# A change to a kernel

A Trainium2 kernel in raw Bass. Each change is traced through the code before it is run; then its result is given, and at the end why.

## The inputs

From the reference program:

~~~python
kernel_name = 'mk_gnn_preln_d4_gnn_r16_9e0f8b'
~~~

The reference program's inputs, by name, type and shape:

~~~text
x: float32 [6250, 96]
src: int32 [100000]
dst: int32 [100000]
L0_gnn_qW: float32 [96, 96]
L0_gnn_kW: float32 [96, 96]
L0_gnn_vW: float32 [96, 96]
L1_gnn_W: float32 [96, 96]
L1_gnn_b: float32 [96]
L3_gnn_W1: float32 [96, 96]
L3_gnn_b1: float32 [96]
L3_gnn_W2: float32 [96, 96]
L3_gnn_b2: float32 [96]
~~~

## The kernel

This version passes the check below. Parts that the changes do not touch are left out, as marked.

~~~python
from contextlib import ExitStack, contextmanager
import concourse.bass as bass
from concourse import mybir
ALU = mybir.AluOpType
ACT = mybir.ActivationFunctionType
AX = mybir.AxisListType
F32, F16, BF16, F8 = mybir.dt.float32, mybir.dt.float16, mybir.dt.bfloat16, mybir.dt.float8e4
I32, U8 = mybir.dt.int32, mybir.dt.uint8
P = 128
NODES, EDGES, D, HEADS = 6250, 100000, 96, 4
DH = D // HEADS
TILES = -(-NODES // P)
LAST = NODES - (TILES - 1) * P
GROUP = 2 * P
GROUPS = -(-NODES // GROUP)
WIDE = GROUPS * GROUP
PAIRS = (TILES + 1) // 2
BTILES = 2 * PAIRS
RUN = 36
CAP = P * RUN
SCAN = 125
COLS = EDGES // SCAN
CHUNK = 5
CHUNKS = GROUPS // CHUNK
AV = D + HEADS + 1
RING = 7
BODIES = TILES // RING
PANEL = TILES * P
LO = 2048.0
SCALE = 64.0
EXACT = 16.0
EPS_LN, EPS_ATT, EPS_MSG = 1e-5, 1e-8, 1e-7
STEPS, ALPHA, BETA = 10, 0.1, 0.9
THETA = BETA ** STEPS + ALPHA * sum(BETA ** i for i in range(STEPS))
class Sig:
    def __init__(self, ctx, nc, name):
        self.sem = ctx.enter_context(nc.semaphore(name))
        self.count = 0
        self.frames = []
    def now(self, more=0):
        value = self.count + more
        for i, per in self.frames:
            if per:
                value = i * per + value
        return self, value
    def by(self, ins, n=1):
        ins.then_inc(self.sem, n)
        self.count += n
        return self.now()
def wait(eng, *tokens):
    for sig, value in tokens:
        if not isinstance(value, int) or value > 0:
            eng.wait_ge(sig.sem, value)
def settle(eng, spare):
    eng.sem_inc(spare.sem, 1)
class Net:
    def __init__(self, nc, ctx):
        self.nc = nc
        self.v, self.a, self.pe, self.pool, self.sp = nc.vector, nc.scalar, nc.tensor, nc.gpsimd, nc.sync
        self.sigs = []
        def sig(name):
            self.sigs.append((name, Sig(ctx, nc, name)))
            return self.sigs[-1][1]
        self.sv, self.sa, self.se, self.sg = sig("sv"), sig("sa"), sig("se"), sig("sg")
        self.ld = sig("ld")
        self.eg = sig("eg")
        self.kv = [sig("kv0"), sig("kv1")]
        self.row = sig("row")
        self.spare = Sig(ctx, nc, "spare")
        self.used = sig("used")
        self.free = sig("free")
        self.done = sig("done")
        self.ring = [sig(f"ring{r}") for r in range(RING)]
        for s, start in ((self.se, 1), (self.used, RING - 1), (self.free, RING),
                         (self.done, RING)):
            self.pe.sem_inc(s.sem, start)
            s.count = start
    def buf(self, ctx, name, shape, dt):
        return ctx.enter_context(self.nc.sbuf_tensor(name, shape, dt))
    def bank(self, ctx, name, dt=F32):
        return ctx.enter_context(self.nc.psum_tensor(name, [P, 2048 // mybir.dt.size(dt)], dt))
    def V(self, ins):
        return self.sv.by(ins)
    def A(self, ins):
        return self.sa.by(ins)
    def E(self, ins):
        return self.se.by(ins)
    def G(self, ins):
        return self.sg.by(ins)
    def meet(self, *engines):
        own = [(self.v, self.sv), (self.a, self.sa), (self.pe, self.se), (self.pool, self.sg)]
        for e in engines:
            for _, s in own:
                wait(e, s.now())
    @contextmanager
    def loop(self, trips, **per):
        start = {n: s.count for n, s in self.sigs}
        if self.se.frames:
            for e in (self.v, self.a, self.pe, self.pool, self.sp):
                settle(e, self.spare)
        with self.nc.Fori(0, trips) as i:
            for n, s in self.sigs:
                s.frames.append((i, per.get(n, 0)))
            yield i
        found = {n: s.count - start[n] for n, s in self.sigs if s.count != start[n]}
        if found != per:
            raise ValueError(f"increments in one pass: {found}")
        for n, s in self.sigs:
            s.frames.pop()
            s.count = start[n] + trips * per.get(n, 0)
def over(ap, n):
    return ap.unsqueeze(2).to_broadcast([ap.shape[0], ap.shape[1], n])
def under(ap, n):
    return ap.unsqueeze(1).to_broadcast([ap.shape[0], n, ap.shape[1]])
def layernorm_relu(n, s):
    v, a = n.v, n.a
# ... lines 117 to 132 left out
def inv_sqrt(n, y, x, t):
    wait(n.a, t)
    t = n.A(n.a.sqrt(y[:], x[:]))
    wait(n.v, t)
    return n.V(n.v.reciprocal(y[:], y[:]))
def linear(n, s, name, src, w, cols, bias, finish, **per):
    a, pe = n.a, n.pe
    rows_in = D + 1 if bias else D
    n.meet(n.v, a, pe, n.pool)
    with ExitStack() as ctx:
        tr = [n.bank(ctx, f"{name}_tr{i}") for i in range(2)]
        mm = [n.bank(ctx, f"{name}_mm{i}") for i in range(4)]
        def stage(i):
            n.A(a.activation(s.stage[:], src[:, bass.ds(RING * i, RING), :], ACT.Copy))
        def body(i, more):
            wait(pe, n.sa.now(), n.sv.now())
            before = n.se.now()
            moved = []
# ... lines 151 to 159 left out
            for j in range(RING):
# ... lines 161 to 164 left out
                o = mm[j % 4][:, 0:cols]
                t = n.E(pe.matmul(o, s.aT[0:rows_in, j * P:(j + 1) * P], w[0:rows_in, 0:cols], start=True, stop=True))
                ends.append(finish(i, j, o, t))
        stage(0)
        with n.loop(BODIES - 1, **per) as i:
            body(i, True)
        body(BODIES - 1, False)
    n.meet(n.v, a, pe, n.pool)
def load_edges(n, s, src_in, dst_in):
    v, pe, sp = n.v, n.pe, n.sp
    with ExitStack() as ctx:
# ... lines 176 to 178 left out
        first_f = n.buf(ctx, "first_f", [1, GROUPS], F32)
        first = n.buf(ctx, "first", [1, GROUPS], I32)
        pc = n.bank(ctx, "pc")
        sp.dma_start(dall[:], dst_in.rearrange("(p e) -> p e", p=SCAN)).then_inc(n.eg.sem, 16)
        n.eg.count += 16
        wait(v, n.eg.now())
        for g in range(GROUPS):
# ... lines 186 to 188 left out
        wait(pe, t)
        t = n.E(pe.matmul(pc[0:1, 0:GROUPS], s.ones[0:SCAN, 0:1], below[:], start=True, stop=True))
        wait(v, t)
        t = n.V(v.tensor_scalar(first_f[:], pc[0:1, 0:GROUPS], float(EDGES - CAP), None, ALU.min))
        wait(v, t)
        t = n.V(v.tensor_copy(first[:], first_f[:]))
        wait(sp, t)
        for g in range(GROUPS):
            at = sp.value_load(first[0:1, g:g + 1], min_val=0, max_val=EDGES - CAP)
            for buf_, arr in ((s.es, src_in), (s.ed, dst_in)):
                sp.dma_start(buf_[:, g, :], arr[bass.ds(at, CAP)].rearrange("(p r) -> p r", p=P)).then_inc(n.eg.sem, 16)
        n.eg.count += 32 * GROUPS
    return n.eg.now()
def bucket_edges(n, s):
    v, a, pe, pool = n.v, n.a, n.pe, n.pool
    with ExitStack() as ctx:
# ... lines 205 to 220 left out
        t = n.G(pool.iota(base[:], [[GROUP, GROUPS]], base=0, channel_multiplier=0,
                          allow_small_or_imprecise_dtypes=True))
        wait(v, t)
        t = n.V(v.memset(keep[:], 1.0))
# ... lines 225 to 241 left out
        flat = "p k r -> p (k r)"
        def count(g, k):
            of_g = bass.ds(g, 1)
            n.meet(pool)
            wait(v, n.sv.now(), n.sg.now(), n.sa.now(-1))
            t = n.V(v.tensor_tensor(bt[k][:, :, 1:RUN + 1], over(s.count1[:, 0:TILES], RUN),
                                    under(tile1[:, of_g, :].rearrange("p g r -> p (g r)"), TILES), ALU.is_equal))
# ... lines 249 to 258 left out
        def place(g, k, t_vals, t_before, later=1):
            wait(v, t_before, n.sv.now(), n.se.now(-later))
            t = n.V(v.tensor_tensor_scan(seen[:].rearrange(flat), keep[:].rearrange(flat), bt[k][:].rearrange(flat), 0.0,
                                         ALU.mult, ALU.add))
            wait(v, t)
            t = n.V(v.tensor_tensor(prod[:], seen[:, :, 1:RUN + 1], bt[k][:, :, 1:RUN + 1], ALU.mult))
            wait(v, t)
            t = n.V(v.tensor_reduce(rank[:], prod[:].rearrange("p k r -> p r k"), AX.X, ALU.add))
            wait(v, t)
            for r in range(RUN):
                t = n.V(v.tensor_scalar(onerank[:, r, :], s.count1[:, 0:P], rank[:, r:r + 1], None, ALU.is_equal))
                if r == 0:
                    wait(pe, t_vals, n.sa.now(-later))
                wait(pe, t)
                te = n.E(pe.matmul(po[:, 0:2 * TILES], onerank[:, r, :], vals[k][:, r, :, :].rearrange("p i k -> p (i k)"),
                                   start=r == 0, stop=r == RUN - 1))
            wait(a, te)
            n.A(a.activation(s.slots[:, :, 0:TILES, bass.ds(g, 1)],
                             po[:, 0:2 * TILES].rearrange("p (i k) -> p i k", i=2).unsqueeze(3), ACT.Copy))
        count(0, 0)
        with n.loop((GROUPS - 1) // 2, sv=2 * (4 + RUN), sg=4, se=2 * (1 + RUN), sa=4) as i:
            was = n.sg.now(), n.sa.now()
            now = count(2 * i + 1, 1)
            place(2 * i, 0, *was)
            count(2 * i + 2, 0)
            place(2 * i + 1, 1, *now)
        place(GROUPS - 1, 0, n.sg.now(), n.sa.now(), later=0)
        n.meet(v, a, pe, pool)
        t = n.V(v.tensor_scalar(base[:], base[:], -1.0, None, ALU.add))
        wait(v, t)
        n.V(v.scalar_tensor_tensor(s.idx[:], s.slots[:, 1, :, :], 1.0,
                                   under(base[:], BTILES), ALU.max, ALU.add))
        t = n.V(v.tensor_scalar(s.slotmax[:], s.slots[:, 0, :, :].rearrange("p k g -> p (k g)"), 0.5, None,
                                ALU.is_gt, ALU.add, accum_out=s.full[:]))
        wait(pe, t)
        t = n.E(pe.matmul(pc[0:1, 0:1], s.ones[:, 0:1], s.full[:], start=True, stop=True))
        wait(v, t)
        n.V(v.tensor_copy(s.filled[:], pc[0:1, 0:1]))
        n.meet(v, a, pe, pool)
def attention_and_adjacency(n, s, ctx):
    nc, v, a, pe, pool, sp = n.nc, n.v, n.a, n.pe, n.pool, n.sp
    CP = 2 * CHUNKS
    UP = GROUPS // 2 + 1
    HOT32 = 5
    class Stage:
        def __init__(self, name, per):
            self.sem, self.per = ctx.enter_context(nc.semaphore(name)), per
            pe.sem_inc(self.sem, per)
        def at(self, pair, e):
            return self, pair * self.per + (e + 1 + self.per)
        def by(self, ins):
            ins.then_inc(self.sem, 1)
    hot, turned, copied, wide = (Stage(f"at_{x}", CP) for x in ("hot", "turned", "copied", "wide"))
    queried, scored, clipped, exped = (Stage(f"at_{x}", CP) for x in ("queried", "scored", "clipped", "exped"))
    weighted, summed = Stage("at_weighted", CP), Stage("at_summed", CP)
    q_in, normed, stored = Stage("at_q_in", 2), Stage("at_normed", 2), Stage("at_stored", 2)
    built_c, built_t, out_c, out_t = (Stage(f"at_{x}", 2 * UP) for x in ("built_c", "built_t", "out_c", "out_t"))
    ix = [n.buf(ctx, f"ix{i}", [P, GROUPS], I32) for i in range(2)]
    sd = [n.buf(ctx, f"sd{i}", [P, 2, GROUPS], F32) for i in range(2)]
    q3 = [n.buf(ctx, f"q3_{i}", [P, 3, D], BF16) for i in range(2)]
    kv = [n.buf(ctx, f"kv_{i}", [P, GROUPS, 2 * D], F32) for i in range(2)]
    row = [n.buf(ctx, f"row_{i}", [P, WIDE], F8) for i in range(2)]
    col = [n.buf(ctx, f"col_{i}", [P, 2 * GROUPS, P], F8) for i in range(2)]
    hs = [n.buf(ctx, f"hs{i}", [P, CHUNK, P], BF16) for i in range(2)]
    hd = [n.buf(ctx, f"hd{i}", [P, CHUNK, GROUP], BF16) for i in range(2)]
    hsT = [n.buf(ctx, f"hsT{i}", [P, CHUNK, P], BF16) for i in range(2)]
    hs32 = [n.buf(ctx, f"hs32_{i}", [P, CHUNK, P], F32) for i in range(HOT32)]
    qk = [n.buf(ctx, f"qk{i}", [P, CHUNK * D], F32) for i in range(2)]
    sc = [n.buf(ctx, f"sc{i}", [P, CHUNK * HEADS], F32) for i in range(2)]
    wv = [n.buf(ctx, f"wv{i}", [P, CHUNK, AV], F32) for i in range(2)]
    rden = [n.buf(ctx, f"rden{i}", [P, HEADS], F32) for i in range(2)]
    most = n.buf(ctx, "most", [P, 2 * UP], F32)
    pt = n.bank(ctx, "pt", BF16)
    pq = [n.bank(ctx, f"pq{i}") for i in range(2)]
    pr = n.bank(ctx, "pr")
    pa = [n.bank(ctx, f"pa{i}") for i in range(4)]
    def gather(X, b):
        wait(pool, weighted.at(X, CHUNKS * (b + 1) - 1 - CP))
        t = n.G(pool.tensor_copy(ix[b][:], s.idx[:, 2 * X + b, :]))
        wait(pool, t)
        settle(pool, n.spare)
        for g in range(GROUPS):
            pool.indirect_dma_start(kv[b][:, g, :], None, s.kv_d, bass.IndirectOffsetOnAxis(
                ap=ix[b][:, g:g + 1], axis=0)).then_inc(n.kv[b].sem, 16)
    def store(X, b):
        for t in (out_c.at(X, UP * (b + 1) - 1), out_t.at(X, UP * (b + 1) - 1)):
            wait(sp, t)
            settle(sp, n.spare)
        sp.dma_start(s.c_d[2 * X + b, :, :], row[b][:].bitcast(U8)).then_inc(n.row.sem, 16)
        sp.dma_start(s.t_d[2 * X + b, :, :], col[b][:].bitcast(U8).rearrange("p m e -> p (m e)")).then_inc(n.row.sem, 16)
        wait(sp, (n.row, X * 64 + 32 * (b + 1)))
        sp.sem_inc(stored.sem, 1)
    def units(e):
        g1 = (e % CHUNKS + 1) * CHUNK
        return [(g // 2 + UP * (e // CHUNKS), g - g % 2, g % 2 + 1)
                for g in range(g1 - CHUNK, g1) if g % 2 == 1 or g == GROUPS - 1]
    def one_hots(X, e):
        b, k, g0 = e // CHUNKS, e % 2, (e % CHUNKS) * CHUNK
        if g0 == 0:
            wait(v, hot.at(X, e - 1))
            t = n.V(v.tensor_copy(sd[b][:], s.slots[:, :, 2 * X + b, :]))
            wait(v, t)
        wait(v, queried.at(X, e - 2), wide.at(X, e - 2))
        for g in range(CHUNK):
            v.tensor_scalar(hs[k][:, g, :], s.count1[:, 0:P], sd[b][:, 0, g0 + g:g0 + g + 1], None, ALU.is_equal)
            t = v.tensor_scalar(hd[k][:, g, :], s.count1[:], sd[b][:, 1, g0 + g:g0 + g + 1], None, ALU.is_equal)
        hot.by(t)
    def turn(X, e):
        wait(pe, hot.at(X, e), copied.at(X, e - 1))
        for g in range(CHUNK):
            t = pe.transpose(pt[:, g * P:(g + 1) * P], hs[e % 2][:, g, :], s.identb[:])
        turned.by(t)
    def copy_turned(X, e):
        wait(a, turned.at(X, e), queried.at(X, e - 2))
        copied.by(a.activation(hsT[e % 2][:].rearrange("p g e -> p (g e)"), pt[:, 0:CHUNK * P], ACT.Copy))
    def copy_wide(X, e):
        wait(a, hot.at(X, e), summed.at(X, e - HOT32))
        wide.by(a.activation(hs32[e % HOT32][:], hs[e % 2][:], ACT.Copy))
    def copy_q(X, b):
        wait(a, queried.at(X, CHUNKS * (b + 1) - 1 - CP))
        q_in.by(a.activation(q3[b][:], s.q3[:, 2 * X + b, :, :], ACT.Copy))
    def query(X, e):
        b, k = e // CHUNKS, e % 2
        wait(pe, copied.at(X, e), scored.at(X, e - 2))
        if e % CHUNKS == 0:
            wait(pe, q_in.at(X, b))
        for g in range(CHUNK):
            for part in range(3):
                t = pe.matmul(pq[k][:, g * D:(g + 1) * D], hsT[k][:, g, :], q3[b][:, part, :],
                              start=part == 0, stop=part == 2)
        queried.by(t)
    def build(X, e):
        k, b, g0 = e % 2, e // CHUNKS, (e % CHUNKS) * CHUNK
        for g in range(CHUNK):
            at = g0 + g
            u, half = at // 2 + UP * b, at % 2
            last = half == 1 or at == GROUPS - 1
            bc, bt = pa[2 * (u % 2)], pa[2 * (u % 2) + 1]
            if half == 0:
                wait(pe, out_c.at(X, u - 2), out_t.at(X, u - 2))
            t = pe.matmul(bc[:, half * GROUP:(half + 1) * GROUP], hs[k][:, g, :], hd[k][:, g, :], start=True, stop=True)
            if last:
                built_c.by(t)
            for m in range(2):
                t = pe.matmul(bt[:, half * GROUP + m * P:half * GROUP + (m + 1) * P],
                              hd[k][:, g, m * P:(m + 1) * P], hs[k][:, g, :], start=True, stop=True)
            if last:
                built_t.by(t)
    def evacuate_c(X, e):
        b = e // CHUNKS
        if e % CHUNKS == 0:
            wait(v, stored.at(X, b - 2))
        for u, g, count in units(e):
            wait(v, built_c.at(X, u), out_c.at(X, u - 1))
            settle(v, n.spare)
            out_c.by(v.tensor_scalar(row[b][:, g * GROUP:(g + count) * GROUP], pa[2 * (u % 2)][:, 0:count * GROUP],
                                     0.0, most[:, u:u + 1], ALU.add, ALU.max, accum_out=most[:, u:u + 1],
                                     saturate=False))
    def evacuate_t(X, e):
        b = e // CHUNKS
        if e % CHUNKS == 0:
            wait(a, stored.at(X, b - 2))
        for u, g, count in units(e):
            wait(a, built_t.at(X, u))
            settle(a, n.spare)
            out_t.by(a.activation(col[b][:, 2 * g:2 * (g + count), :].rearrange("p m e -> p (m e)"),
                                  pa[2 * (u % 2) + 1][:, 0:count * GROUP], ACT.Copy, saturate=False))
    def score(X, e):
        b, k, g0 = e // CHUNKS, e % 2, (e % CHUNKS) * CHUNK
        if g0 == 0:
            wait(v, (n.kv[b], X * (16 * GROUPS) + 16 * GROUPS))
        wait(v, queried.at(X, e), clipped.at(X, e - 2), exped.at(X, e - 2))
        scored.by(v.tensor_tensor(qk[k][:].rearrange("p (g d) -> p g d", d=D),
                                  pq[k][:, 0:CHUNK * D].rearrange("p (g d) -> p g d", d=D),
                                  kv[b][:, g0:g0 + CHUNK, 0:D], ALU.mult))
        wait(v, scored.at(X, e))
        t = n.V(v.tensor_reduce(sc[k][:], qk[k][:].rearrange("p (h d) -> p h d", d=DH), AX.X, ALU.add))
        wait(v, t)
        clipped.by(v.tensor_scalar(sc[k][:], sc[k][:], 10.0, -10.0, ALU.min, ALU.max))
    def exponent(X, e):
        k = e % 2
        wait(a, clipped.at(X, e), summed.at(X, e - 2))
        exped.by(a.activation(wv[k][:, :, D:D + HEADS], sc[k][:].rearrange("p (g h) -> p g h", h=HEADS), ACT.Exp))
    def weigh(X, e):
        b, k, g0 = e // CHUNKS, e % 2, (e % CHUNKS) * CHUNK
        wait(v, exped.at(X, e))
        weighted.by(v.tensor_tensor(
            wv[k][:, :, 0:D].rearrange("p g (h d) -> p g h d", d=DH),
            kv[b][:, g0:g0 + CHUNK, D:2 * D].rearrange("p g (h d) -> p g h d", d=DH),
            wv[k][:, :, D:D + HEADS].unsqueeze(3).to_broadcast([P, CHUNK, HEADS, DH]), ALU.mult))
    def total(X, e):
        b, k, g0 = e // CHUNKS, e % 2, (e % CHUNKS) * CHUNK
        wait(pe, weighted.at(X, e), wide.at(X, e))
        if g0 == 0:
            wait(pe, normed.at(X, b - 1))
        for g in range(CHUNK):
            t = pe.matmul(pr[:, 0:AV], hs32[e % HOT32][:, g, :], wv[k][:, g, :],
                          start=g0 + g == 0, stop=g0 + g == GROUPS - 1)
        summed.by(t)
    def normalize(X, e):
        b = e // CHUNKS
        wait(v, summed.at(X, e), normed.at(X, b - 2))
        t = n.V(v.tensor_scalar(rden[b][:], pr[:, D:D + HEADS], EPS_ATT, None, ALU.add))
        wait(v, t)
        t = n.V(v.reciprocal(rden[b][:], rden[b][:]))
        wait(v, t)
        n.V(v.tensor_tensor(s.R[:, 2 * X + b, :].rearrange("p (h d) -> p h d", d=DH),
                            pr[:, 0:D].rearrange("p (h d) -> p h d", d=DH), over(rden[b][:], DH), ALU.mult))
        wait(v, n.sv.now())
        normed.by(v.tensor_copy(s.odeg[:, bass.ds(2 * X + b, 1)], pr[:, AV - 1:AV]))
    def step(X, c, first=False):
        def behind(stages, lag):
            e = c - lag
            if e < 0 and not first:
                for f in stages:
                    f(X - 1, e + CP)
            elif 0 <= e < CP:
                for f in stages:
                    f(X, e)
        behind([one_hots], 0)
        behind([evacuate_c, evacuate_t], 1)
        if (c - 4) % CP in (CHUNKS - 1, CP - 1):
            behind([normalize], 4)
        if c % CP in (0, CHUNKS - 2) and c < CP:
            copy_q(X, int(c > 0))
        behind([turn, copy_turned], 0)
        behind([query], 1)
        behind([build], 0)
        behind([score, exponent], 2)
        behind([copy_wide], 0)
        behind([weigh, total], 3)
        if c % CHUNKS == 0:
            behind([lambda x, e: store(x, e // CHUNKS)], 1)
    n.meet(v, a, pe, pool)
    for i in range(2):
        n.V(v.memset(wv[i][:, :, AV - 1:AV], 1.0))
    n.V(v.memset(most[:], 0.0))
    n.meet(v, a, pe, pool)
    LAG = 4
    for b in range(2):
        gather(0, b)
    for c in range(LAG):
        step(0, c, first=True)
    with n.loop(PAIRS - 1, sv=18, sg=2) as i:
        for b in range(2):
            gather(i + 1, b)
        for c in range(LAG, CP):
            step(i, c, first=True)
        for c in range(LAG):
            step(i + 1, c)
    for c in range(LAG, CP + LAG):
        step(PAIRS - 1, c, first=True)
    n.row.count += 64 * PAIRS
    for sig in n.kv:
        sig.count += 16 * GROUPS * PAIRS
    n.meet(v, a, pe, pool, sp)
    for e in (v, a, pe, pool, sp):
        wait(e, (n.row, 64 * PAIRS), normed.at(PAIRS - 1, 1), out_t.at(PAIRS - 1, 2 * UP - 1))
    t = n.V(v.tensor_reduce(s.most[:], most[:], AX.X, ALU.max))
    n.meet(v, a, pe, pool, sp)
def aggregate(n, s, ps, panels, U, cols, finish):
    pe, sp = n.pe, n.sp
    mat = s.t_d if panels else s.c_d
    if not panels:
        wait(sp, n.done.now())
    def body(i):
        used0, free0, done0 = n.used.now(), n.free.now(), n.done.now()
        for r in range(RING):
            if panels or r == RING - 1:
                wait(sp, (n.done, done0[1] + (r + 1) - RING))
            else:
                wait(sp, (n.used, used0[1] + (r + 1) - (RING - 1)))
            settle(sp, n.spare)
            slot = s.ring[:, r, :]
            if panels:
                src = mat[RING * i + r, :, 0:PANEL]
                n.ring[r].by(sp.dma_start(slot, src), 16)
            else:
                src = mat[r * RING:(r + 1) * RING, :, bass.ds(i * (RING * P), RING * P)].rearrange("t p e -> p t e")
                n.ring[r].by(sp.dma_start(slot.rearrange("p (t e) -> p t e", t=RING), src), 16)
        w8 = s.ring[:].bitcast(F8)
        if panels:
            for r in range(RING):
                wait(pe, n.ring[r].now(), (n.free, free0[1] + (r + 1) - RING))
                settle(pe, n.spare)
                w = w8[:, r, :].rearrange("p (k e) -> p k e", e=P)
                for k in range(TILES):
                    t = pe.matmul(ps[r][:, 0:cols], w[:, k, :], U[:, k, 0:cols], start=k == 0, stop=k == TILES - 1)
                t = n.done.by(t)
                finish(i, r, ps[r], t)
        else:
            ends = []
            for r in range(RING):
                wait(pe, n.ring[r].now())
                settle(pe, n.spare)
                w = w8[:, r, :].rearrange("p (t j e) -> p t j e", t=RING, j=RING)
                for q in range(RING):
                    for j in range(RING):
                        if r == 0 and q == 0:
                            wait(pe, (n.free, free0[1] + (j + 1) - RING))
                            settle(pe, n.spare)
                        t = pe.matmul(ps[j][:, 0:cols], w[:, q, j, :], U[:, r * RING + q, 0:cols],
                                      start=r == q == 0, stop=r == q == RING - 1)
                        if r == q == RING - 1:
                            ends.append(n.done.by(t))
                if r < RING - 1:
                    n.used.by(t)
            for j in range(RING):
                finish(i, j, ps[j], ends[j])
    return body
def split16(n, src, U, at, t):
    v, a = n.v, n.a
    hi = U[:, :, at:at + D]
    wait(a, t)
    t = n.A(a.activation(hi, src, ACT.Copy))
    wait(v, t)
    t = n.V(v.tensor_tensor(src, src, hi, ALU.subtract))
    wait(a, t)
    return n.A(a.activation(U[:, :, at + D:at + 2 * D], src, ACT.Copy, scale=LO))
def softmax_dense(n, s, ps):
    v, a = n.v, n.a
    t_h = layernorm_relu(n, s)
    with ExitStack() as ctx:
        cols = 4 * D + 1
        U = n.buf(ctx, "u1", [P, TILES, cols], F16)
# ... lines 584 to 586 left out
        Y = n.buf(ctx, "y1", [P, TILES, D], F32)
# ... lines 588 to 594 left out
        def finish(i, j, p_, t):
            tile = bass.ds(RING * i + j, 1)
            sums = p_[:, 0:4 * D].rearrange("p (w h d) -> p w h d", w=2, h=2)
            wait(a, t)
# ... lines 599 to 613 left out
        n.meet(v, a, n.pe)
        body = aggregate(n, s, ps, False, U, cols, finish)
        with n.loop(BODIES, used=RING - 1, free=RING, done=RING, sv=7 * RING, sa=RING,
                    **{f"ring{r}": 16 for r in range(RING)}) as i:
            n.meet(v, a)
# ... lines 619 to 634 left out
def appnp_end(n, s, u):
    v = n.v
    rc = s.col[1]
    t = n.V(v.reciprocal(rc[:], rc[:]))
    wait(v, t)
    t = n.V(v.scalar_tensor_tensor(s.T, u, 1.0 / (SCALE * THETA), over(rc[:], D), ALU.mult, ALU.mult))
    wait(v, t)
    n.V(v.tensor_tensor(s.X[:], s.X[:], s.T, ALU.add))
    n.meet(v, n.a, n.pe, n.pool)
def appnp_dense(n, s, ps):
# ... lines 645 to 647 left out
    with ExitStack() as ctx:
        Ua = n.buf(ctx, "u2a", [P, TILES, 2 * D], F16)
        Ub = n.buf(ctx, "u2b", [P, TILES, 2 * D], F16)
        UF = n.buf(ctx, "u2f", [P, TILES, D], F32)
# ... lines 652 to 656 left out
        def finish_into(Un):
            def finish(i, j, p_, t):
                tile = bass.ds(RING * i + j, 1)
                wait(a, t)
                t = n.A(a.activation(lo[j][:], p_[:, D:2 * D], ACT.Copy, scale=1.0 / LO))
# ... lines 662 to 674 left out
            return finish
        per = dict(free=RING, done=RING, sv=2 * RING, sa=4 * RING,
                   **{f"ring{r}": 16 for r in range(RING)})
        with n.loop(STEPS // 2, **{k: 2 * BODIES * c for k, c in per.items()}):
            for U, Un in ((Ua, Ub), (Ub, Ua)):
                n.meet(pe)
                body = aggregate(n, s, ps, True, U, 2 * D, finish_into(Un))
                with n.loop(BODIES, **per) as i:
                    n.meet(v, a)
                    body(i)
        n.meet(v, a, pe, n.pool)
        appnp_end(n, s, UF[:])
def gcn_begin(n, s):
    v = n.v
    t_h = layernorm_relu(n, s)
    deg, dinv, g = s.col
    wait(v, t_h)
    t = n.V(v.tensor_scalar(deg[:], s.ideg[:], 1.0, None, ALU.add))
    t = inv_sqrt(n, dinv, deg, t)
    wait(v, t)
    n.V(v.tensor_scalar(g[:], dinv[:], 1.0 / SCALE, None, ALU.mult))
def gcn_dense(n, s, ps):
# ... lines 697 to 700 left out
    with ExitStack() as ctx:
        U = n.buf(ctx, "u3", [P, TILES, 3 * D], F16)
        UD = n.buf(ctx, "ud3", [P, TILES, D], F32)
# ... lines 704 to 709 left out
        def close(i, j, t, scale):
            tile = bass.ds(RING * i + j, 1)
            wait(v, t)
            t = n.V(v.tensor_tensor(z[j][:], z[j][:], UD[:, tile, :].rearrange("p a d -> p (a d)"), ALU.add))
            wait(v, t)
            n.V(v.tensor_scalar(s.T[:, tile, :].rearrange("p a d -> p (a d)"), z[j][:], scale[:, tile], None, ALU.mult))
        def finish1(i, j, p_, t):
            wait(a, t)
            t = n.A(a.activation(lo[j][:], p_[:, D:2 * D], ACT.Copy, scale=1.0 / LO))
            wait(v, t)
            t = n.free.by(v.tensor_tensor(z[j][:], lo[j][:], p_[:, 0:D], ALU.add))
            close(i, j, t, g)
        n.meet(v, a, pe)
        body = aggregate(n, s, ps, False, U, 2 * D, finish1)
        with n.loop(BODIES, sv=2 * RING, sa=RING, **ring_per) as i:
            n.meet(v, a)
            body(i)
        n.meet(v, a, pe, n.pool)
def gcn_second_dense(n, s, ps):
# ... lines 729 to 731 left out
    with ExitStack() as ctx:
        U = n.buf(ctx, "u4", [P, TILES, 3 * D], BF16)
        UD = n.buf(ctx, "ud4", [P, TILES, D], F32)
# ... lines 735 to 746 left out
        def finish(i, j, p_, t):
            tile = bass.ds(RING * i + j, 1)
            wait(a, t)
            t = n.A(a.activation(lo[j][:], p_[:, 2 * D:3 * D], ACT.Copy))
            wait(v, t)
            t = n.V(v.tensor_tensor(z[j][:], lo[j][:], p_[:, D:2 * D], ALU.add))
            wait(v, t)
            t = n.free.by(v.tensor_tensor(z[j][:], z[j][:], p_[:, 0:D], ALU.add))
            wait(v, t)
            t = n.V(v.tensor_tensor(z[j][:], z[j][:], UD[:, tile, :].rearrange("p a d -> p (a d)"), ALU.add))
            wait(v, t)
            n.V(v.tensor_scalar(s.T[:, tile, :].rearrange("p a d -> p (a d)"), z[j][:], dinv[:, tile], None, ALU.mult))
        n.meet(v, a, pe)
        body = aggregate(n, s, ps, False, U, 3 * D, finish)
        with n.loop(BODIES, sv=3 * RING, sa=RING, **ring_per) as i:
            n.meet(v, a)
            body(i)
# ... lines 764 to 766 left out
def add_to_x(n, s):
    def finish(i, j, p_, t):
        x = s.X[:, bass.ds(RING * i + j, 1), :].rearrange("p a d -> p (a d)")
        wait(n.v, t)
        return n.V(n.v.tensor_tensor(x, p_, x, ALU.add))
    return finish
def relu_to_h(n, s):
    def finish(i, j, p_, t):
        wait(n.a, t)
        return n.A(n.a.activation(s.H[:, bass.ds(RING * i + j, 1), :].rearrange("p a d -> p (a d)"), p_, ACT.Relu))
    return finish
def relu_add_to_x(n, s):
    def finish(i, j, p_, t):
        x = s.X[:, bass.ds(RING * i + j, 1), :].rearrange("p a d -> p (a d)")
        wait(n.v, t)
        return n.V(n.v.scalar_tensor_tensor(x, p_, 0.0, x, ALU.max, ALU.add))
    return finish
def keep_tile(n, into):
    def finish(i, j, p_, t):
        wait(n.v, t)
        return n.V(n.v.tensor_copy(into[:, bass.ds(RING * i + j, 1), :].rearrange("p a d -> p (a d)"), p_))
    return finish
def split_q(n, s, q):
    half = TILES // 2
    parts = [slice(0, half), slice(half, TILES)]
    at = [n.sv.now()] * 2
    for part in range(3):
        for h, tiles in enumerate(parts):
            wait(n.a, at[h])
            at[h] = n.A(n.a.activation(s.q3[:, tiles, part, :], q[:, tiles, :], ACT.Copy))
        for h, tiles in enumerate(parts):
            if part < 2:
                wait(n.v, at[h])
                at[h] = n.V(n.v.tensor_tensor(q[:, tiles, :], q[:, tiles, :], s.q3[:, tiles, part, :], ALU.subtract))
def gnn(nc, x_in, src_in, dst_in, qw, kw, vw, w1, b1, w31, b31, w32, b32, out):
    with ExitStack() as top:
# ... lines 803 to 805 left out
        s.kv_d = nc.dram_tensor("kv_rows", [NODES, 2 * D], F32).ap()
        s.c_d = nc.dram_tensor("adjacency", [BTILES, P, WIDE], U8).ap()
        s.t_d = nc.dram_tensor("adjacency_t", [BTILES, P, WIDE], U8).ap()
        s.X = n.buf(top, "X", [P, TILES, D], F32)
        s.H = n.buf(top, "H", [P, TILES, D], F32)
        s.R = n.buf(top, "T", [P, BTILES, D], F32)
# ... lines 812 to 829 left out
        for i, w in enumerate((qw, kw, vw)):
            sp.dma_start(wq[:, i * D:(i + 1) * D], w).then_inc(n.ld.sem, 16)
        for b_, w, bias in zip(wl, (w1, w31, w32), (b1, b31, b32)):
            sp.dma_start(b_[0:D, :], w).then_inc(n.ld.sem, 16)
            sp.dma_start(b_[D:D + 1, :], bias.rearrange("(a n) -> a n", a=1)).then_inc(n.ld.sem, 16)
        sp.dma_start(s.X[:, 0:TILES - 1, :],
                     x_in[0:NODES - LAST, :].rearrange("(k p) f -> p k f", p=P)).then_inc(n.ld.sem, 16)
        wait(sp, t)
        sp.dma_start(s.X[0:LAST, TILES - 1, :], x_in[NODES - LAST:NODES, :]).then_inc(n.ld.sem, 16)
        n.ld.count += 16 * 11
        t_loaded = n.ld.now()
        n.G(pool.memset(s.ones[:], 1.0))
        n.G(pool.memset(s.ident[:], 0.0))
        t = n.G(pool.iota(s.count1[:], [[1, GROUP]], base=1, channel_multiplier=0,
                          allow_small_or_imprecise_dtypes=True))
        wait(pool, t)
        n.G(pool.affine_select(out=s.ident[:], in_=s.ident[:], compare_op=ALU.not_equal, fill=1.0, base=0,
# ... lines 847 to 854 left out
        with ExitStack() as ctx:
            s.q3 = n.buf(ctx, "q3", [P, BTILES, 3, D], BF16)
            s.slots = n.buf(ctx, "slots", [P, 2, BTILES, GROUPS], F32)
            s.idx = n.buf(ctx, "idx", [P, BTILES, GROUPS], I32)
            s.slotmax = n.buf(ctx, "slotmax", [P, BTILES * GROUPS], BF16)
            with ExitStack() as c2:
# ... lines 861 to 869 left out
                with ExitStack() as c3:
                    qkv = n.buf(c3, "qkv", [P, TILES, 3 * D], F32)
                    linear(n, s, "qkv", s.H, wq, 3 * D, False, keep_tile(n, qkv), sv=RING, sa=3, se=2 * RING)
                    wait(sp, n.sv.now())
                    sp.dma_start(s.kv_d[0:NODES - LAST, :].rearrange("(k p) f -> p k f", p=P),
                                 qkv[:, 0:TILES - 1, D:3 * D]).then_inc(n.ld.sem, 16)
                    sp.dma_start(s.kv_d[NODES - LAST:NODES, :], qkv[0:LAST, TILES - 1, D:3 * D]).then_inc(n.ld.sem, 16)
                    n.ld.count += 32
                    split_q(n, s, qkv[:, :, 0:D])
                    for e in (v, pool, sp, a):
# ... lines 880 to 883 left out
        with ExitStack() as ctx:
            pf = n.bank(ctx, "pf")
            high = n.buf(ctx, "high", [1, 1], F32)
            wait(pe, n.sv.now())
            t = n.E(pe.matmul(pf[0:1, 0:P], s.most[:], s.ident[:], start=True, stop=True))
            wait(v, t)
            t = n.V(v.tensor_reduce(high[:], pf[0:1, 0:P], AX.X, ALU.max))
# ... lines 891 to 899 left out
            n.meet(v, a, pe, pool, sp)
        before = [sig.count for _, sig in n.sigs]
        with nc.If(dense > 0):
            dense_layers(n, s, wl, out)
        for (_, sig), count in zip(n.sigs, before):
            sig.count = count
        with nc.Else():
            edge_layers(n, s, wq, wl, src_in, dst_in, out)
def add_attention(n, s):
    t = n.V(n.v.tensor_tensor(s.X[:], s.X[:], s.H[:], ALU.add))
    wait(n.v, t)
    n.V(n.v.tensor_tensor(s.X[:], s.X[:], s.T, ALU.add))
def store_x(n, s, out):
    wait(n.sp, n.sv.now())
    n.sp.dma_start(out[0:NODES - LAST, :].rearrange("(k p) f -> p k f", p=P),
                   s.X[:, 0:TILES - 1, :]).then_inc(n.ld.sem, 16)
    n.sp.dma_start(out[NODES - LAST:NODES, :], s.X[0:LAST, TILES - 1, :]).then_inc(n.ld.sem, 16)
    n.ld.count += 32
    wait(n.sp, n.ld.now())
def dense_layers(n, s, wl, out):
    add_attention(n, s)
    with ExitStack() as ctx:
        s.ring = n.buf(ctx, "ring", [P, RING, PANEL], U8)
        with ExitStack() as banks:
            ps = [n.bank(banks, f"sum1_{j}") for j in range(RING)]
            softmax_dense(n, s, ps)
        linear(n, s, "l1", s.T, wl[0], D, True, add_to_x(n, s), sv=RING, sa=3, se=2 * RING)
        with ExitStack() as banks:
            ps = [n.bank(banks, f"sum2_{j}") for j in range(RING)]
            appnp_dense(n, s, ps)
            gcn_dense(n, s, ps)
        linear(n, s, "l3a", s.T, wl[1], D, True, relu_to_h(n, s), sa=3 + RING, se=2 * RING)
        with ExitStack() as banks:
            ps = [n.bank(banks, f"sum3_{j}") for j in range(RING)]
            gcn_second_dense(n, s, ps)
        linear(n, s, "l3b", s.T, wl[2], D, True, relu_add_to_x(n, s), sv=RING, sa=3, se=2 * RING)
    store_x(n, s, out)
class Edges:
    def __init__(self, n, s, ctx, src_in, dst_in):
        self.n, self.s = n, s
        self.src = n.buf(ctx, "e_src", [SCAN, COLS], I32)
        self.dst = n.buf(ctx, "e_dst", [SCAN, COLS], I32)
        self.ix = n.buf(ctx, "e_ix", [SCAN, 2], I32)
        self.rel = n.buf(ctx, "e_rel", [SCAN, 1], F32)
        self.hot = n.buf(ctx, "e_hot", [SCAN, P], F32)
        self.count0 = n.buf(ctx, "e_count0", [SCAN, P], F32)
        self.row = n.buf(ctx, "e_row", [SCAN, 3 * D], F32)
        self.msg = n.buf(ctx, "e_msg", [SCAN, 2 * D + 1], F32)
        self.sc = n.buf(ctx, "e_sc", [SCAN, HEADS], F32)
        self.acc = n.buf(ctx, "e_acc", [P, TILES, 2 * D + 1], F32)
        self.ps = n.bank(ctx, "e_ps")
        self.m_d = n.nc.dram_tensor("e_pairs", [TILES * P, 2 * D + 1], F32).ap()
        self.u_d = n.nc.dram_tensor("e_rows", [TILES * P, D], F32).ap()
        for b, arr in ((self.src, src_in), (self.dst, dst_in)):
            n.sp.dma_start(b[:], arr.rearrange("(p e) -> p e", p=SCAN)).then_inc(n.ld.sem, 16)
        n.ld.count += 32
        n.V(n.v.tensor_scalar(self.count0[:], s.count1[0:SCAN, 0:P], 1.0, None, ALU.subtract))
        wait(n.v, n.ld.now())
        wait(n.pool, n.ld.now())
    def publish(self, table, rows):
        n = self.n
        n.meet(n.sp)
        n.sp.dma_start(table.rearrange("(k p) f -> p k f", p=P), rows).then_inc(n.ld.sem, 16)
        n.ld.count += 16
        for e in (n.v, n.a, n.pool):
            wait(e, n.ld.now())
    def sum(self, loads, key, width, message=None, **per):
        n, s = self.n, self.s
        v, a, pe, pool = n.v, n.a, n.pe, n.pool
        acc = self.acc[:, :, 0:width]
        n.meet(v, a, pe, pool)
        n.V(v.memset(acc, 0.0))
        per = {"sv": per.get("sv", 0) + 1 + 3 * TILES, "sa": per.get("sa", 0), "se": TILES,
               "sg": len(loads), "kv0": 16 * len(loads)}
        with n.loop(COLS, **{k: c for k, c in per.items() if c}) as e:
            n.meet(v, a, pe, pool)
            for m, (table, index, into) in enumerate(loads):
                t = n.G(pool.tensor_copy(self.ix[:, m:m + 1], index[:, bass.ds(e, 1)]))
                wait(pool, t)
                settle(pool, n.spare)
                n.kv[0].by(pool.indirect_dma_start(into, None, table, bass.IndirectOffsetOnAxis(
                    ap=self.ix[:, m:m + 1], axis=0)), 16)
            n.V(v.tensor_copy(self.rel[:], key[:, bass.ds(e, 1)]))
            wait(v, n.kv[0].now())
            wait(a, n.kv[0].now())
            wait(pe, n.kv[0].now())
            if message is not None:
                message()
            with n.loop(TILES, sv=3, se=1) as b:
                n.meet(v, pe)
                t = n.V(v.tensor_scalar(self.hot[:], self.count0[:], self.rel[:], None, ALU.is_equal))
                wait(pe, t)
                tp = n.E(pe.matmul(self.ps[:, 0:width], self.hot[:], self.msg[:, 0:width], start=True, stop=True))
                wait(v, t)
                n.V(v.tensor_scalar(self.rel[:], self.rel[:], float(P), None, ALU.subtract))
                wait(v, tp)
                part = acc[:, bass.ds(b, 1), :].rearrange("p a d -> p (a d)")
                n.V(v.tensor_tensor(part, part, self.ps[:, 0:width], ALU.add))
        n.meet(v, a, pe, pool)
def edge_layers(n, s, wq, wl, src_in, dst_in, out):
    v, a, nc = n.v, n.a, n.nc
    with ExitStack() as ctx:
        qkv = n.buf(ctx, "e_all", [P, TILES, 3 * D], F32)
        def keep(i, j, p_, t):
            wait(a, t)
            return n.A(a.activation(qkv[:, bass.ds(RING * i + j, 1), :].rearrange("p a d -> p (a d)"), p_, ACT.Copy))
        linear(n, s, "e_qkv_lin", s.H, wq, 3 * D, False, keep, sa=3 + RING, se=2 * RING)
        q_d = nc.dram_tensor("e_qkv", [TILES * P, 3 * D], F32).ap()
        n.meet(n.sp)
        n.sp.dma_start(q_d.rearrange("(k p) f -> p k f", p=P), qkv[:]).then_inc(n.ld.sem, 16)
        n.ld.count += 16
        for e in (v, a, n.sp, n.pool):
            wait(e, n.ld.now())
    with ExitStack() as ctx:
        E = Edges(n, s, ctx, src_in, dst_in)
        E.q_d = q_d
        kv = n.buf(ctx, "e_kv", [SCAN, 3 * D], F32)
# ... lines 1017 to 1065 left out
        with n.loop(STEPS, sv=1 + COLS * (1 + 3 * TILES) + 2, se=COLS * TILES, sg=COLS, kv0=16 * COLS, ld=16):
# ... lines 1067 to 1075 left out
        for name, w, finish, per in (("e_l3a", wl[1], relu_to_h, dict(sa=3 + RING)),
                                     ("e_l3b", wl[2], relu_add_to_x, dict(sv=RING, sa=3))):
# ... lines 1078 to 1086 left out
_INS = ["x", "src", "dst", "L0_gnn_qW", "L0_gnn_kW", "L0_gnn_vW", "L1_gnn_W", "L1_gnn_b",
        "L3_gnn_W1", "L3_gnn_b1", "L3_gnn_W2", "L3_gnn_b2"]
_OUTS = [((NODES, D), "float32")]
def kernel(**inputs):
# ... lines 1091 to 1095 left out
    for name in _INS:
        arr = np.ascontiguousarray(inputs[name])
        arrays[f"in_{name}_dram"] = arr
        args.append(nc.dram_tensor(f"in_{name}_dram", arr.shape, mybir.dt.from_np(arr.dtype), kind="ExternalInput").ap())
    for i, (shape, dtype) in enumerate(_OUTS):
        args.append(nc.dram_tensor(f"out_{i}_dram", shape, mybir.dt.from_np(np.dtype(dtype)), kind="ExternalOutput").ap())
# ... lines 1102 to 1105 left out
~~~

## The check

Each version is built for the chip and then run in the instruction-level simulator with its race detector on. The run must end, and the outputs must be finite and agree with the reference within bounds. A version can fail by a data race, a semaphore race, a deadlock, NaN or inf, wrong values, a read of memory that it has not written, or a refusal by the build. The simulator fills memory that was never written with NaN and refuses most reads of bytes that still belong to an earlier tile.

## Change 1, to the kernel above

~~~diff
--- before.py
+++ after.py
@@ -310,6 +310,7 @@
             ins.then_inc(self.sem, 1)
     hot, turned, copied, wide = (Stage(f"at_{x}", CP) for x in ("hot", "turned", "copied", "wide"))
     queried, scored, clipped, exped = (Stage(f"at_{x}", CP) for x in ("queried", "scored", "clipped", "exped"))
+    gathered = [ctx.enter_context(nc.semaphore(f"at_kv{e}")) for e in range(CP)]
     weighted, summed = Stage("at_weighted", CP), Stage("at_summed", CP)
     q_in, normed, stored = Stage("at_q_in", 2), Stage("at_normed", 2), Stage("at_stored", 2)
     built_c, built_t, out_c, out_t = (Stage(f"at_{x}", 2 * UP) for x in ("built_c", "built_t", "out_c", "out_t"))
@@ -333,13 +334,16 @@
     pr = n.bank(ctx, "pr")
     pa = [n.bank(ctx, f"pa{i}") for i in range(4)]
     def gather(X, b):
-        wait(pool, weighted.at(X, CHUNKS * (b + 1) - 1 - CP))
-        t = n.G(pool.tensor_copy(ix[b][:], s.idx[:, 2 * X + b, :]))
-        wait(pool, t)
-        settle(pool, n.spare)
-        for g in range(GROUPS):
-            pool.indirect_dma_start(kv[b][:, g, :], None, s.kv_d, bass.IndirectOffsetOnAxis(
-                ap=ix[b][:, g:g + 1], axis=0)).then_inc(n.kv[b].sem, 16)
+        for e in range(b * CHUNKS, (b + 1) * CHUNKS):
+            wait(pool, weighted.at(X, e - CP))
+            if e == b * CHUNKS:
+                wait(pool, n.sg.now())
+                t = n.G(pool.tensor_copy(ix[b][:], s.idx[:, 2 * X + b, :]))
+                wait(pool, t)
+            settle(pool, n.spare)
+            for g in range(e % CHUNKS * CHUNK, (e % CHUNKS + 1) * CHUNK):
+                pool.indirect_dma_start(kv[b][:, g, :], None, s.kv_d, bass.IndirectOffsetOnAxis(
+                    ap=ix[b][:, g:g + 1], axis=0)).then_inc(gathered[e], 16)
     def store(X, b):
         for t in (out_c.at(X, UP * (b + 1) - 1), out_t.at(X, UP * (b + 1) - 1)):
             wait(sp, t)
@@ -425,8 +429,7 @@
                                   pa[2 * (u % 2) + 1][:, 0:count * GROUP], ACT.Copy, saturate=False))
     def score(X, e):
         b, k, g0 = e // CHUNKS, e % 2, (e % CHUNKS) * CHUNK
-        if g0 == 0:
-            wait(v, (n.kv[b], X * (16 * GROUPS) + 16 * GROUPS))
+        v.wait_ge(gathered[e], X * (16 * CHUNK) + 16 * CHUNK)
         wait(v, queried.at(X, e), clipped.at(X, e - 2), exped.at(X, e - 2))
         scored.by(v.tensor_tensor(qk[k][:].rearrange("p (g d) -> p g d", d=D),
                                   pq[k][:, 0:CHUNK * D].rearrange("p (g d) -> p g d", d=D),
@@ -466,20 +469,20 @@
                             pr[:, 0:D].rearrange("p (h d) -> p h d", d=DH), over(rden[b][:], DH), ALU.mult))
         wait(v, n.sv.now())
         normed.by(v.tensor_copy(s.odeg[:, bass.ds(2 * X + b, 1)], pr[:, AV - 1:AV]))
-    def step(X, c, first=False):
+    def step(X, c, first=False, chunks=CP):
         def behind(stages, lag):
             e = c - lag
             if e < 0 and not first:
                 for f in stages:
                     f(X - 1, e + CP)
-            elif 0 <= e < CP:
+            elif 0 <= e < chunks:
                 for f in stages:
                     f(X, e)
         behind([one_hots], 0)
         behind([evacuate_c, evacuate_t], 1)
         if (c - 4) % CP in (CHUNKS - 1, CP - 1):
             behind([normalize], 4)
-        if c % CP in (0, CHUNKS - 2) and c < CP:
+        if c % CP in (0, CHUNKS - 2) and c < chunks - 1:
             copy_q(X, int(c > 0))
         behind([turn, copy_turned], 0)
         behind([query], 1)
@@ -495,25 +498,25 @@
     n.V(v.memset(most[:], 0.0))
     n.meet(v, a, pe, pool)
     LAG = 4
-    for b in range(2):
-        gather(0, b)
+    last_tiles = TILES - 2 * (PAIRS - 1)
+    gather(0, 0)
     for c in range(LAG):
         step(0, c, first=True)
     with n.loop(PAIRS - 1, sv=18, sg=2) as i:
-        for b in range(2):
-            gather(i + 1, b)
+        gather(i, 1)
+        gather(i + 1, 0)
         for c in range(LAG, CP):
             step(i, c, first=True)
         for c in range(LAG):
             step(i + 1, c)
-    for c in range(LAG, CP + LAG):
-        step(PAIRS - 1, c, first=True)
-    n.row.count += 64 * PAIRS
-    for sig in n.kv:
-        sig.count += 16 * GROUPS * PAIRS
+    if last_tiles == 2:
+        gather(PAIRS - 1, 1)
+    for c in range(LAG, last_tiles * CHUNKS + LAG):
+        step(PAIRS - 1, c, first=True, chunks=last_tiles * CHUNKS)
+    n.row.count += 32 * TILES
     n.meet(v, a, pe, pool, sp)
     for e in (v, a, pe, pool, sp):
-        wait(e, (n.row, 64 * PAIRS), normed.at(PAIRS - 1, 1), out_t.at(PAIRS - 1, 2 * UP - 1))
+        wait(e, n.row.now(), normed.at(PAIRS - 1, last_tiles - 1), out_t.at(PAIRS - 1, last_tiles * UP - 1))
     t = n.V(v.tensor_reduce(s.most[:], most[:], AX.X, ALU.max))
     n.meet(v, a, pe, pool, sp)
 def aggregate(n, s, ps, panels, U, cols, finish):
~~~

### Trace

1. The diff, hunk by hunk.
 - Hunk 1 adds ten semaphores `gathered[0..9]`, starting at 0.
 - Hunk 2 splits `gather` into five chunks, each with its own `weighted` wait. It touches `ix[b]`, `kv[b]`, `s.idx`, `sg` and `gathered[e]`.
 - Hunk 3 makes `score` wait on `gathered[e]` for every chunk instead of on `n.kv[b]` once per half.
 - Hunk 4 gives `step` a `chunks` limit and alters the bound of `copy_q`.
 - Hunk 5 moves the gathers, drops the second half of the last pair, and changes the counts of `row` and `kv` and the final waits.

2. Constants. `TILES` is 49, `PAIRS` 25, `BTILES` 50, `GROUPS` 25, `CHUNKS` 5, `CP` 10, `UP` 13, and `last_tiles = 49 - 48 = 1`. `Net` holds 20 semaphores, there are 17 `Stage` objects, and the change adds 10. That makes 47 against the 256 of the Trainium skill's overview.

3. Does `gathered[e]` reach the value that `score` awaits? Each chunk issues five gathers of 16, so 80 per pair. The wait is `X * (16 * CHUNK) + 16 * CHUNK`: 80 for X=0, 1040 for X=12, 2000 for X=24. Could a later pair's increments meet an earlier wait? Chunk e of X+1 is issued after `weighted.at(X + 1, e - CP)`, and that increment follows `score(X, e)` on Vector, behind the wait itself. All 80 are needed and no others can be in flight, so the semaphore side closes.

4. Is `kv[b]` safe from early overwrite? Take X=1, e=3: `weighted.at(1, -7)` is 10 + (-7+1+10) = 14. `weighted` starts at 10 and chunk 3 of pair 0 brings it to 14. `weigh(0, 3)` is the last reader of columns 15..19 of `kv[0]`, and `score(0, 3)` came earlier and was awaited through `exped`. The chunkwise wait covers exactly the columns overwritten.

5. Can the new gather order deadlock? Pool runs `gather(0, 0)`, then per pass `gather(i, 1)` and `gather(i+1, 0)`.
 - In the prologue, `score(0, 0)` and `score(0, 1)` need only `gather(0, 0)`, whose waits are 1..5 against the initial 10.
 - In pass i, `gather(i, 1)` needs `weighted(i-1, 5..9)`. The last of them falls in `step(i, 2)`, in the tail of pass i-1 (for i=0 the initial 10 suffices). `score(i, 5)` comes at c=7 of pass i.
 - `gather(i+1, 0)` needs `weighted(i, 0..4)`, finished by c=7. Its first user, `score(i+1, 0)`, is at c=2 of the tail.
 
 There is no cycle. A pass adds sg=2, and sv is still 2+10+6=18, so the check in `loop` agrees.

6. The last pair. The loop ends with i=23, and the tail then runs c=4..8 with `chunks=5`.
 - `one_hots(24, 4)` and `build(24, 4)` run at c=4, evacuation of chunk 4 and `store(24, 0)` at c=5, `score` at 6, `weigh` at 7, `normalize` at 8.
 - `copy_q(24, 1)` already ran in the tail of pass 23; it copies to `q3[1]` and nothing reads that.
 - `normed` ends at 2+49=51, and `normed.at(24, 0)` is 48+3=51.
 - `out_t` ends at 26+624+13=663, and the final wait is 24*26+12+1+26=663.
 - `row` ends at 24*64+32=1568, which is 32*49.
 
 All final waits are met. `copy_q` with the default `chunks` tests c<9, and c=0 and 3 still pass.

7. What is no longer written? `s.c_d[49]`, `s.t_d[49]`, `s.R[:, 49]` and `s.odeg[:, 49]`. `aggregate` reads `mat[RING * i + r]` up to 48 in panels, and `t` up to 48 otherwise, so the DRAM rows are not missed. `most` is cleared by memset before its reduction. The shape and readers of `s.odeg`, and the definition of `s.T`, stand in left-out lines; nothing is guessed about them.

8. `n.kv[0]` no longer moves in attention, and its count no longer moves either. `Edges.sum` starts from 0 on both sides, so that agrees.

9. Now `ix[b]`. The removed line waited for `weighted` of the last chunk of the half, CHUNKS*(b+1)-1 of the earlier pair. That came after the full count of `n.kv[b]`, hence after all 25 gathers that used `ix[b]` as offsets. The new code rewrites the entire `ix[b]` at the first chunk: `t = n.G(pool.tensor_copy(ix[b][:], s.idx[:, 2 * X + b, :]))`. What orders this write behind the older gathers' reads?

10. Run `gather(1, 0)` in pass 0. The wait is `weighted.at(1, -10)`, value 11, raised by `weigh(0, 0)` at c=3. Before it, Vector has waited on `gathered[0]` and, through `score(0, 1)` in the same step, on `gathered[1]`. Thus ten gathers have landed. The gathers of chunks 2, 3 and 4, with offsets `ix[0][:, 10:25]`, increment `gathered[2..4]`, which nothing has awaited: `score(0, 2)` comes at c=4. The copy may therefore start with fifteen gathers incomplete. A middle trip, X=13, has the same shape with value 131.

11. Does the added `wait(pool, n.sg.now())` close it? `sg` counts only the Pool copies, and the last was that of `ix[1]` in `gather(0, 1)`, already awaited there. It says nothing of any gather's completion. It does place the Pool's own work of issuing the `ix[0]` gathers earlier, since every core takes instructions in order. If offsets are consumed wholly during descriptor generation on Pool, the old reads are over by then. The Trainium skill's DMA page says that the Q7 cores compute SWDGE descriptors, and that the ordering a kernel author has is the completion semaphore. It does not say when an offset operand is released. With the reads counted to the DMA until its semaphore, the copy is unordered with fifteen reads.

12. `ix[1]` has the same gap. `gather(i, 1)` rewrites it after `weighted(i-1, 5)`, which Vector raises behind the wait on `gathered[6]`, while chunks 7..9 are not covered.

13. Weighing. Counts, deadlock, `kv` reuse and the shortened last pair all close. The one ordering removed without an equal replacement is completion of all gathers before `ix[b]` is rewritten. The forecast is a data race on `ix[b]`, first possible in `gather(1, 0)`. The doubt is that a reading at issue time would order it, and the version would then pass.

Verdict before the run: it fails with a data race (chance of passing: 45 in 100).

### Result

The version failed with a data race.

~~~text
RaceCondition: Single-core race (core 0)
WRITE(ix0) without proper synchronization with prior op READ(ix0) that updates at_kv2 to 16, but this WRITE only waited on at_kv2 >= 0.
Prior Instruction I-1787 :  PL DMACopy out=[dt.float32@kv_0_set+1920:[[4800, 128], [1, 192]]] in=[dt.float32@kv_rows_set:[[192, 6250], [1, 192]], dt.int32@ix0_set+10:[[25, 128], [1, 1]], R[Pool_last_index_1785]] queue=qPoolDynamic mode=Copy oob_is_err=True cce_op=AluOpType.bypass single_packet=False ant_dge_precooked=False  update:S[at_kv2]+=16
Current Instruction I-2297 :  PL TensorCopy out=[dt.int32@ix0_set:[[25, 128], [1, 25]]] in=[dt.int32@idx_set:R[Pool_tmp_2304][[1250, 128], [1, 25]]]  update:S[sg]++1
~~~

## Trying a fix

Step 10 found this: the message's `WRITE(ix0)` rewrites all 25 columns, while the prior read at `ix0_set+10` belongs to chunk 2, counted by `at_kv2`. The repair rewrites only columns whose gathers `weighted` covers; copying per chunk keeps the chunkwise waits and also mends `ix[1]`.

~~~diff
--- before.py
+++ after.py
@@ -339,6 +339,7 @@
             if e == b * CHUNKS:
                 wait(pool, n.sg.now())
-                t = n.G(pool.tensor_copy(ix[b][:], s.idx[:, 2 * X + b, :]))
-                wait(pool, t)
+            cols = slice(e % CHUNKS * CHUNK, (e % CHUNKS + 1) * CHUNK)
+            t = n.G(pool.tensor_copy(ix[b][:, cols], s.idx[:, 2 * X + b, cols]))
+            wait(pool, t)
             settle(pool, n.spare)
             for g in range(e % CHUNKS * CHUNK, (e % CHUNKS + 1) * CHUNK):
@@ -503,5 +504,5 @@
     for c in range(LAG):
         step(0, c, first=True)
-    with n.loop(PAIRS - 1, sv=18, sg=2) as i:
+    with n.loop(PAIRS - 1, sv=18, sg=2 * CHUNKS) as i:
         gather(i, 1)
         gather(i + 1, 0)
~~~

Each copy follows `weighted` of the same chunk one pair earlier, which Vector raises behind its wait for all five gathers of that chunk, so the rewritten offsets are no longer being read. Ten copies per pass need `sg=2 * CHUNKS`, which the count check confirms. The remaining risk is a fault in the shortened last pair that the first race hid, for instance in a left-out reader of tile 49; that seems small. Chance of passing: 86 in 100.

The patched version passed the check.

The run confirms that copying offsets chunk by chunk removes the reported race, and that `sg=2 * CHUNKS` agrees with the loop's count. The patch cures the fault, for `ix[1]` too, and the chunkwise gathers stay. It gives up the single copy per half: Pool makes ten copies a pass, each awaited before its gathers. Neither edit was tested alone, and the patched version was not run on a chip.

## Why change 1 failed

The rule that the check applies, from the message: a gather's read of its offsets counts as open until the writing engine is ordered after that gather's own semaphore increment, for example by a wait, its own or one passed on by another engine. Before the change, `wait(pool, weighted.at(X, CHUNKS * (b + 1) - 1 - CP))` protected the copy, because Vector had awaited the full count of `n.kv[b]` before it raised that value. The Trainium skill's DMA page names the completion semaphore as the ordering that an author has; whether a chip would come to harm here is left open.

The trace in hindsight. The forecast was right. Steps 9 and 10 decided it: they name the writer, the fifteen uncovered gathers and the value 11, and the reported read is of the first of those fifteen. One statement in step 11 is false: "`sg` counts only the Pool copies". `n.G` also counts `pool.memset` and `pool.iota`; the true fact is that no gather increments `sg`, so the conclusion stands. The doubt in steps 11 and 13, whether offsets are released at issue, is settled for the checker, which counts the read until the semaphore. For a chip it stays open. Step 12's gap on `ix[1]` is in the failing version by the same code, though the message reports only `ix0`; the patched version copies its columns chunk by chunk as well. Step 7 left `s.odeg` and `s.T` open on left-out lines; the patched version passed with them as they are.

To carry over. When one wait that guarded a whole buffer is split into per-chunk waits, check every other buffer that wait guarded; here the offset tile `ix[b]` was rewritten whole, while the new wait covered two of the five chunks reading it.
